# A change to a kernel

A Trainium2 kernel in raw Bass. Each change is traced through the code before it is run; then its result is given, and at the end why.

## The inputs

From the reference program:

~~~python
kernel_name = 'mk_seq_preln_d2_jaxref_r8_3889a9'
~~~

The reference program's inputs, by name, type and shape:

~~~text
L0_attn_x: float32 [4, 512, 256]
L0_attn_w_project: float32 [768, 256]
L0_attn_w_out: float32 [256, 256]
L0_ffn_router_w: float32 [2048, 256]
L0_ffn_router_b: float32 [2048]
L0_ffn_expert_w: float32 [8, 256, 256]
L0_ffn_expert_b: float32 [8, 256]
L1_attn_w_qkv: float32 [3072, 256]
L1_attn_w_proj: float32 [256, 2048]
L1_ffn_gate_W_packed: int32 [2048, 128]
L1_ffn_gate_scales: float32 [2048, 8]
L1_ffn_up_W_packed: int32 [2048, 128]
L1_ffn_up_scales: float32 [2048, 8]
L1_ffn_down_W_packed: int32 [256, 1024]
L1_ffn_down_scales: float32 [256, 64]
~~~

## The kernel

This version passes the check below. Parts that the changes do not touch are left out, as marked.

~~~python
from contextlib import ExitStack
from itertools import chain, islice
import numpy as np
import concourse.bass as bass
from concourse import mybir
F32 = mybir.dt.float32
F32R = mybir.dt.float32r
BF16 = mybir.dt.bfloat16
I32 = mybir.dt.int32
ALU = mybir.AluOpType
ACT = mybir.ActivationFunctionType
AX_X = mybir.AxisListType.X
P = 128
B = 4
S = 512
D = 256
KC = D // P
G = S // P
BANK = 512
# ... lines 20 to 23 left out
    def sb(self, name, shape, dt, side="left"):
        return self.stack.enter_context(self.nc.sbuf_tensor(name, shape, dt, side=side))
    def sem(self, name):
        return self.stack.enter_context(self.nc.semaphore(name))
def reach(eng, sem, value):
    if not (isinstance(value, int) and value <= 0):
        eng.wait_ge(sem, value)
def wait_alone(eng, sem, value, passed):
    eng.wait_ge(sem, value)
    eng.sem_inc(passed, 1)
# ... lines 34 to 61 left out
class Dequant:
# ... lines 63 to 73 left out
    def fetch(self, sp, n, parity, w, s):
        if not isinstance(n, int) or n >= 2:
            wait_alone(sp, self.scaled, n - 1, self.passed_sp)
        sp.dma_start(self.packed[parity], w).then_inc(self.load[parity], 16)
        for k in range(8):
            rows = self.scales[parity][16 * k:16 * (k + 1), :]
            sp.dma_start(rows, s[k:k + 1, :].to_broadcast([16, UC])).then_inc(self.load[parity], 16)
# ... lines 81 to 91 left out
    def weights(self, pool, n, parity, use, w_lo, w_hi):
# ... lines 93 to 95 left out
        wait_alone(pool, self.load[parity], 16 * 9 * (use + 1), passed)
        pool.tensor_copy(self.plane[parity][:, UC // 4:].bitcast(U8), low_bytes).then_inc(self.gathered, 1)
# ... lines 98 to 107 left out
HD0 = D // H0
HG = 4
NG = H0 // HG
HB = 32
STK = 4 * HD0
# ... lines 113 to 123 left out
def max_work(g):
    return [("max", (g, n)) for n in range(10)]
PREPARE = [("xT", 0), ("xT", 1), ("qk", 0), ("qk", 1), ("qk", 2), ("qk", 3)]
START = PREPARE + max_work(0) + max_work(1)[:2] + [("turn", 0)] + max_work(1)[2:]
# ... lines 128 to 138 stand in the diff
    ]
# ... lines 140 to 152 stand in the diff
def layer0_attention(nc, glob, A):
    X, ps, ident, identb = glob["X"], glob["ps"], glob["ident"], glob["identb"]
    passed_dve, passed_pool, passed_sp = glob["passed"]
    scratch_q, scratch_k = glob["scratch_q"], glob["scratch_k"]
    with ExitStack() as stack:
        st = Store(nc, stack)
# ... lines 159 to 167 stand in the diff
        half = st.sb("half0", [P, G], F32)
        xn = st.sb("xn0", [P, G, D], F32)
        xT_hi = st.sb("xT0_hi", [P, KC, S], BF16)
        xT_lo = st.sb("xT0_lo", [P, KC, S], BF16)
        qk_hi = st.sb("qk_hi", [P, 4, S], BF16)
        qk_lo = st.sb("qk_lo", [P, 4, S], BF16)
        qs = st.sb("qs", [SHIFT + 2, H0, S], BF16)
        ks = st.sb("ks", [SHIFT + 2, H0, S], BF16)
        v = st.sb("v0", [P, G, H0, HB], F32)
        bm = st.sb("bm", [P, H0 // 2, 20], F32)
        mx = st.sb("mx", [P, H0, G], F32)
        mt_hi = st.sb("mt_hi", [HG * G, P], BF16)
# ... lines 180 to 187 stand in the diff
        b_part = st.sb("b_part", [2, 3, EQ], BF16)
        quarters = [(w[:, :, :].rearrange("p c (q n) -> p q c n", q=B)) for w in
                    (glob["rw_hi"], glob["rw_lo"], glob["ew_hi"], glob["ew_lo"])]
        b3_q = glob["stage"][:, :, :].rearrange("r m (q n) -> r q m n", q=B)
# ... lines 192 to 196 left out
        load, load_wo = st.sem("load0"), st.sem("load0_wo")
        const, const_v = st.sem("const0"), st.sem("const0v")
        wsplit_hi, wsplit_lo = st.sem("wsplit0_hi"), st.sem("wsplit0_lo")
        s_stat, s_mv, s_rstd = st.sem("stat0"), st.sem("mv0s"), st.sem("rstd0s")
        s_xn, s_xhi, s_xlo, s_qkhi = st.sem("xn0s"), st.sem("xhi0"), st.sem("xlo0"), st.sem("qkhi")
        s_scr, s_stk = st.sem("scr"), [st.sem(f"stack{g}") for g in range(NG)]
        s_work, s_taken, s_mx = st.sem("bank_work"), st.sem("bank_taken"), st.sem("row_max")
# ... lines 204 to 211 stand in the diff
        def st_col(u, n):
            width = S - P * ST_UNITS[u][0]
# ... lines 214 to 225 stand in the diff
            with eng.Fori(1, B - 1) as b:
                batch(b, False, False)
            batch(B - 1, False, True)
        with nc.Block() as block:
            @block.sync
            def _(sp):
                for b in range(B):
                    sp.dma_start(X[:, b, :, :], A["x"][b].rearrange("(g p) d -> p g d", p=P)).then_inc(
                        x_rest if b else x_first, 16)
# ... lines 235 to 244 stand in the diff
                            wait_alone(sp, s_stk[g], STACKED * b, passed_sp)
                    for n, scr in enumerate((scratch_q, scratch_k)):
                        for part, buf in enumerate((qk_hi, qk_lo)):
                            sp.wait_ge(s_taken, qk_work[2 * n + 1] + 1)
                            sp.dma_start(scr[part].rearrange("(m p) t -> p m t", p=P),
                                         buf[:, 2 * n:2 * n + 2, :]).then_inc(s_scr, 16)
                    wait_alone(sp, s_scr, 64 * b + 64, passed_sp)
                def stack_group(b, g):
                    reach(sp, s_st, 6 * (NG * (b - 1) + g + 1))
                    heads = slice(HG * g, HG * (g + 1))
                    for scr, dst, hi_lo_rows in ((scratch_q, qs, ((0, 2), (1, 3))), (scratch_k, ks, ((0, 1), (2, 3)))):
                        for part, rows in enumerate(hi_lo_rows):
                            for r in rows:
                                sp.dma_start(dst[HD0 * r:HD0 * (r + 1), heads, :],
                                             scr[part].rearrange("(h d) t -> d h t", d=HD0)[:, heads, :]
                                             ).then_inc(s_stk[g], 16)
                def shift_group(t, g, turned):
                    for part, (buf, done, count) in enumerate(((mt_hi, s_mthi, t + 1), (mt_lo, s_taken, turned + 1))):
                        sp.wait_ge(done, count)
# ... lines 264 to 271 left out
                def batch(b, first, last):
# ... lines 273 to 279 left out
                    for g, order, n, odd in schedule(b, first, last):
                        work = [x for kind, x in order if kind == "work"]
                        if not (last and g == NG - 1):
                            g_next = (g + 1) % NG
                            shift_group(NG * b + g + 1, g_next, n + work.index(("turn", g_next)))
                        if not last:
                            if g == 0:
                                copy_parts(b + 1, [n + work.index(("qk", m)) for m in range(4)])
                            stack_group(b + 1, g)
                    wait_alone(sp, s_next, NEXT * b + NEXT, passed_sp)
                    if first:
                        wait_alone(sp, rows_set, E + 1, passed_sp)
                    for part in range(3):
                        for m in range(2):
                            sp.dma_start(b3_q[part:part + 1, b, m, :], b_part[m:m + 1, part, :]).then_inc(s_b3, 16)
                all_batches(sp, batch)
                sp.wait_ge(s_b3, 96 * B)
            @block.gpsimd
            def _(pool):
                for e in range(E):
                    pool.memset(glob["stage"][0:4, 0, D * e:D * (e + 1)], -e * ZERO_STEP).then_inc(rows_set, 1)
# ... lines 301 to 314 stand in the diff
                            if n is not None:
                                wait_alone(pool, s_next, NEXT * b + n, passed_pool)
                            ins().then_inc(s_next, 1)
                        return piece
                    r_hi, r_lo, e_hi, e_lo = (q[:, b] for q in quarters)
                    def first():
# ... lines 321 to 327 left out
                    return [
                        first,
# ... lines 330 to 338 left out
                def root(b):
                    wait_alone(pool, s_mv, G * b + G, passed_pool)
                    pool.tensor_scalar(rstd[:, :], mv[:, :, 1], EPS, None, ALU.add).then_inc(s_rstd, 1)
                    wait_alone(pool, s_rstd, 2 * b + 1, passed_pool)
                    pool.tensor_tensor(rstd[:, :], rstd[:, :], half[:, :], ALU.pow).then_inc(s_rstd, 1)
# ... lines 344 to 352 stand in the diff
                    if not last:
                        root(b + 1)
                    for g in range(NG):
                        for u, (kt, heads) in enumerate(ST_UNITS):
                            wait_alone(pool, s_exp, 6 * (NG * b + g) + u + 1, passed_pool)
                            t = pt[kt][:, heads[0]:heads[-1] + 1, 0:P]
                            pool.affine_select(out=t, in_=t, compare_op=ALU.is_ge, fill=0.0, base=0,
                                               pattern=[[0, len(heads)], [1, P]],
                                               channel_multiplier=-1).then_inc(s_msk, 1)
                            if g and u % 2:
                                more()
                all_batches(pool, batch)
            @block.tensor
# ... lines 366 to 374 stand in the diff
                        for a, b_ in ((0, 0), (0, 1), (1, 0)):
                            mm = pe.matmul(out, lhs[a](c), rhs[b_](c), start=(n == 0), stop=(n == 3 * KC - 1))
                            n += 1
                    return mm
                def x_transposed(b, c, out):
                    pe.wait_ge(s_xn, G * b + G)
                    for g in range(G):
                        mm = pe.transpose(out(P, P * g), xn[:, g, P * c:P * (c + 1)], ident[:, :])
                    return mm
# ... lines 384 to 388 left out
                def value_rows(half_, out):
                    for t in (2 * half_, 2 * half_ + 1):
                        mm = three(out(D, D * (t % 2)),
                                   [lambda c: xT_hi[:, c, P * t:P * (t + 1)], lambda c: xT_lo[:, c, P * t:P * (t + 1)]],
                                   [lambda c: w_hi[:, c, 2 * D:], lambda c: w_lo[:, c, 2 * D:]])
                    return mm
                def max_scores(b, g, i, o):
# ... lines 396 to 399 left out
                    while i < 4:
# ... lines 401 to 404 left out
                        pe.matmul(ps[:, o + P * i:o + P * (i + w)], qs[0:SHIFT, h, P * j:P * (j + 1)],
                                  ks[0:SHIFT, h, P * k0:P * (k0 + w)], start=(i == 0), stop=False, skip_group_check=True)
                        i += w
# ... lines 408 to 419 stand in the diff
                    return pe.transpose(out(P)[0:HG * G, :],
                                        mx[:, HG * g:HG * (g + 1), :].rearrange("p h j -> p (h j)"), ident[:, :])
                def work(b, n, parity, kind, arg, ahead, t_next=0):
                    reach(pe, s_taken, n - 1)
                    def out(width=BANK, off=0):
                        return bank(MAXB[parity], width, off)
                    mm = {
                        "xT": lambda: x_transposed(ahead, arg, out),
                        "qk": lambda: queries_keys(ahead, arg, out),
# ... lines 429 to 434 stand in the diff
                def score_unit(b, g, u):
                    kt, heads = ST_UNITS[u]
                    t = NG * b + g
                    if u == 0:
                        pe.wait_ge(s_shift, 32 * t + 32)
                    reach(pe, s_exp, 6 * t + u - 1)
                    for i, h in enumerate(heads):
                        c, w = st_col(u, i)
                        h += HG * g
                        mm = pe.matmul(ps[:, c:c + w], ks[:, h, P * kt:P * (kt + 1)], qs[:, h, P * kt:],
                                       start=True, stop=True, skip_group_check=True)
                    mm.then_inc(s_st, 1)
                def values(b, g, kt, values_taken):
                    t = NG * b + g
                    pe.wait_ge(s_msk, 6 * t + (2, 4, 5, 6)[kt])
                    if kt == 0:
                        reach(pe, s_raw, t)
                        if g == 0:
                            pe.wait_ge(s_taken, values_taken)
                    for h in range(HG):
                        mm = pe.matmul(ps[HB * h:HB * (h + 1), PVB * BANK + P * kt:(PVB + 1) * BANK],
# ... lines 456 to 468 stand in the diff
                        t, i, first_n = NG * b + g, 0, n
                        for kind, arg in order:
# ... lines 471 to 491 stand in the diff
                        act.activation(xT_hi[:, arg, :], bank(MAXB[parity]), ACT.Copy).then_inc(s_xhi, 1)
                    if kind == "qk":
                        act.wait_ge(s_work, n + 1)
# ... lines 495 to 500 stand in the diff
                    t, (kt, heads) = NG * b + g, ST_UNITS[u]
                    act.wait_ge(s_st, 6 * t + u + 1)
                    reach(act, s_pv, G * (t - 1) + kt + 1)
                    c, w = st_col(u, 0)
                    per = BANK // w
                    src = ps[:, c:c + len(heads) // per * BANK].rearrange(
                        "p (h q) -> p h q", h=len(heads))[:, :, 0:w]
                    act.activation(pt[kt][:, heads[0]:heads[-1] + 1, :], src, ACT.Exp).then_inc(s_exp, 1)
                def batch(b, first, last):
                    for g, order, n, odd in schedule(b, first, last):
                        i = 0
                        for kind, arg in order:
                            if kind == "score":
                                exponentials(b, g, arg)
                            elif kind == "work":
                                take(b + 1, n + i, (odd + i) % 2, *arg)
# ... lines 517 to 525 stand in the diff
                    dve.wait_ge(*((x_first, 16) if isinstance(b, int) and b == 0 else (x_rest, 16 * (B - 1))))
                    for g in range(G):
                        dve.bn_stats(stats[:, g, :], X[:, b, g, :]).then_inc(s_stat, 1)
# ... lines 529 to 537 stand in the diff
                dve.wait_ge(wsplit_hi, 1)
                dve.tensor_tensor(w_lo[:, :, :], w_f[:, :, :], w_hi[:, :, :], ALU.subtract).then_inc(wsplit_lo, 1)
                def normalised(b):
                    dve.wait_ge(s_rstd, 2 * b + 2)
                    for g in range(G):
                        dve.tensor_scalar(xn[:, g, :], X[:, b, g, :], mv[:, g, 0:1], rstd[:, g:g + 1],
                                          ALU.subtract, ALU.mult).then_inc(s_xn, 1)
                def take(b, n, parity, kind, arg, ahead, t_next=0):
                    src = bank(MAXB[parity])
                    if kind == "xT":
                        dve.wait_ge(s_xhi, 2 * ahead + arg + 1)
                        ins = dve.tensor_tensor(xT_lo[:, arg, :], src, xT_hi[:, arg, :], ALU.subtract)
                    elif kind == "qk":
                        dve.wait_ge(s_qkhi, 4 * ahead + arg + 1)
                        reach(dve, s_scr, 64 * ahead)
                        ins = dve.scalar_tensor_tensor(qk_lo[:, arg, :], src, (HD0 ** -0.5 if arg < 2 else 1.0),
                                                       qk_hi[:, arg, :], ALU.mult, ALU.subtract)
                    elif kind == "v":
                        dve.wait_ge(s_work, n + 1)
                        ins = dve.tensor_copy(v[:, 2 * arg:2 * arg + 2, :, 0:HD0],
                                              src.rearrange("p (t h d) -> p t h d", t=2, d=HD0))
                    elif kind == "turn":
                        dve.wait_ge(s_work, n + 1)
                        reach(dve, s_shift, 32 * t_next)
                        dve.tensor_scalar(mt_hi[:, :], src[0:HG * G, 0:P], -1.0, None, ALU.mult).then_inc(s_mthi, 1)
# ... lines 563 to 568 stand in the diff
                        ins = dve.tensor_tensor(xr, src.rearrange("p (t n) -> p t n", t=2), xr, ALU.add)
                    else:
                        g, i = arg
                        dve.wait_ge(s_work, n + 1)
                        ins = dve.tensor_reduce(bm[:, 2 * g + i // 5, 4 * (i % 5):4 * (i % 5) + 4],
                                                src.rearrange("p (k q) -> p k q", k=4), AX_X, ALU.max)
                    ins.then_inc(s_taken, 1)
                    if kind == "xT":
                        dve.wait_ge(s_taken, n + 1)
                        dve.sem_inc(s_xlo, 1)
                    if kind == "max" and arg[1] == 9:
                        row_max(arg[0], n)
                def row_max(g, n):
                    pr = slice(2 * g, 2 * g + 2)
                    dve.wait_ge(s_taken, n + 1)
                    m4 = mx[:, HG * g:HG * (g + 1), :].rearrange("p (r h) j -> p r h j", h=2)
                    dve.tensor_reduce(m4[:, :, :, 3], bm[:, pr, 0:8].rearrange("p r (h k) -> p r h k", h=2), AX_X, ALU.max)
                    dve.tensor_reduce(m4[:, :, :, 2], bm[:, pr, 8:16].rearrange("p r (h k) -> p r h k", h=2)[:, :, :, 0:3],
                                      AX_X, ALU.max)
# ... lines 588 to 599 stand in the diff
                def batch(b, first, last):
                    if not last:
                        statistics(b + 1)
                    for g, order, n, odd in schedule(b, first, last):
# ... lines 604 to 620 stand in the diff
def tie_break(e):
    return (4 - e) * STEP
def rstd_ops(pool, mv, rstd, half, s_mv, s_rstd, i, passed):
    wait_alone(pool, s_mv, 4 * i + 4, passed)
# ... lines 625 to 627 left out
def layer0_mixture(nc, glob, A):
    X, ps, ident = glob["X"], glob["ps"], glob["ident"]
    passed_dve, passed_pool, _ = glob["passed"]
    with ExitStack() as stack:
        st = Store(nc, stack)
        rw_hi, rw_lo, ew_hi, ew_lo = (glob[n] for n in ("rw_hi", "rw_lo", "ew_hi", "ew_lo"))
        b3 = glob["stage"][0:4, :, :]
        q_next = st.sb("q_next", [P, KC, NW // B], F32)
        p_next = st.sb("p_next", [P, H1 // B, D], F32)
# ... lines 637 to 657 left out
        load_next, s_next, const = st.sem("load_next1"), st.sem("next1"), st.sem("const1")
# ... lines 659 to 668 left out
        def bank(n, width=BANK, off=0):
            return ps[:, n * BANK + off:n * BANK + off + width]
# ... lines 671 to 680 left out
        with nc.Block() as block:
# ... lines 682 to 691 left out
            def _(pool):
                pool.memset(half[:, :], -0.5).then_inc(const, 1)
                pool.memset(ones4[:, :], 1.0).then_inc(const, 1)
                for e in range(E):
                    pool.tensor_scalar(ties[:, e, :], glob["identb"][:, :], tie_break(e), None, ALU.mult).then_inc(const, 1)
# ... lines 697 to 723 left out
            def _(pe):
                pe.wait_ge(const, 2 + E)
                def products(out, x_hi, x_lo, w_hi, w_lo, cols, bias):
                    pe.matmul(out, ones4[:, :], bias, start=True, stop=False)
                    for c in range(KC):
                        pe.matmul(out, x_hi(c), w_hi[:, c, cols], start=False, stop=False)
                        pe.matmul(out, x_hi(c), w_lo[:, c, cols], start=False, stop=False)
                        mm = pe.matmul(out, x_lo(c), w_hi[:, c, cols], start=False, stop=(c == KC - 1))
# ... lines 732 to 739 left out
                def router(b, n, t):
# ... lines 741 to 749 left out
                    for u in range(NU):
                        pe.wait_ge(s_abs, NU * n + u + 1)
                        for e in (2 * u, 2 * u + 1):
                            mm = pe.matmul(bank(u, D, D * (e % 2)), ties[:, e, :], mag[:, e, :], start=False, stop=True,
                                           skip_group_check=True)
                        mm.then_inc(s_pert, 1)
# ... lines 756 to 774 left out
            def _(act):
                def x_parts(b):
                    reach(act, s_xblo, 4 * b)
                    for c in range(KC):
                        act.wait_ge(s_tp, 2 * b + c + 1)
                        act.activation(xr_hi[:, c, :], bank(c), ACT.Copy).then_inc(s_xhi, 1)
                        act.activation(xf[:, c, :], bank(c), ACT.Copy).then_inc(s_xhi, 1)
                def tile_high(b, n, t):
                    act.wait_ge(s_xhi, 4 * b + 4)
                    reach(act, s_u, NU * (n - 1))
                    act.activation(xb_hi[t % 2][:, :, :], xf[:, :, P * t:P * (t + 1)], ACT.Copy).then_inc(s_xbhi, 1)
                def logits(n, t):
# ... lines 787 to 790 left out
                    for u in range(NU):
# ... lines 792 to 795 left out
                        act.activation(lg[t % 2][:, 2 * u:2 * u + 2, :],
                                       bank(u).rearrange("p (e o) -> p e o", e=2), ACT.Copy).then_inc(s_lg, 1)
# ... lines 798 to 804 left out
                def batch(b, first, last):
                    for t, n, after in tiles(b, last):
# ... lines 807 to 813 left out
                        if t == 0:
                            act.wait_ge(load_next, 32 * b + 32)
                            act.activation(wq_q[0][:, b], q_next[:, :, :], ACT.Copy).then_inc(s_next_hi, 1)
                            act.activation(wp_q[0][:, b], p_next[:, :, :], ACT.Copy).then_inc(s_next_hi, 1)
                all_batches(act, batch)
            @block.vector
            def _(dve):
                dve.wait_ge(const, 2)
# ... lines 822 to 827 left out
                def normalised(b):
                    dve.wait_ge(s_rstd, 2 * b + 2)
                    for j in range(4):
                        dve.tensor_scalar(xn[:, j, :], X[:, b, j, :], mv[:, j, 0:1], rstd[:, j:j + 1],
                                          ALU.subtract, ALU.mult).then_inc(s_xn, 1)
# ... lines 833 to 872 left out
                def weigh(b, n, t):
# ... lines 874 to 876 left out
                    for u in range(NU):
                        dve.wait_ge(s_u, NU * n + u + 1)
                        for e in (0, 1):
                            dve.scalar_tensor_tensor(x, bank(4 + u, D, D * e), c_t[:, 2 * u + e:2 * u + e + 1], x,
                                                     ALU.mult, ALU.add).then_inc(s_c, 1)
# ... lines 882 to 907 left out
def layer1_attention(nc, glob, A):
    X, ps, ident = glob["X"], glob["ps"], glob["ident"]
    passed_dve, passed_pool, passed_sp = glob["passed"]
    with ExitStack() as stack:
        st = Store(nc, stack)
# ... lines 913 to 943 left out
        const = st.sem("const2")
# ... lines 945 to 953 left out
        def bank(n, width=BANK, off=0):
            return ps[:, n * BANK + off:n * BANK + off + width]
# ... lines 956 to 965 left out
        with nc.Block() as block:
# ... lines 967 to 976 left out
            def _(pool):
                pool.memset(half[:, :], -0.5).then_inc(const, 1)
                pool.memset(mask[:, :], -1.0e30).then_inc(const, 1)
                for m in range(P // 8):
                    pool.wait_ge(const, 2 + m)
                    mk = mask[:, :].rearrange("p (b q) -> p b q", q=8)
                    pool.affine_select(out=mk, in_=mk, compare_op=ALU.not_equal, fill=0.0, base=-8 * m,
                                       pattern=[[0, 4], [-1, 8]], channel_multiplier=1).then_inc(const, 1)
                pool.wait_ge(const, 2 + P // 8)
                pool.tensor_scalar(same[:, :], mask[:, 0:8], 0.0, None, ALU.is_ge).then_inc(const, 1)
# ... lines 987 to 993 left out
            def _(pe):
                def three(out, lhs, rhs, chunks, **kw):
                    n = 0
                    for c in range(chunks):
                        for a, b_ in ((0, 0), (0, 1), (1, 0)):
                            mm = pe.matmul(out, lhs[a](c), rhs[b_](c), start=(n == 0), stop=(n == 3 * chunks - 1), **kw)
                            n += 1
                    return mm
                def turn(g):
# ... lines 1003 to 1008 left out
                def queries_keys(g, tiles):
                    pe.wait_ge(s_xhi, 2 * g + 2)
                    pe.wait_ge(s_xlo, 2 * g + 2)
                    for m in tiles:
# ... lines 1013 to 1017 left out
                        three(bank(m % 2),
                              [lambda c: wq_hi[:, c, w:w + P], lambda c: wq_lo[:, c, w:w + P]],
                              [lambda c: xT_hi[:, c, :], lambda c: xT_lo[:, c, :]], KC).then_inc(s_qk, 1)
                def values(g):
                    reach(pe, s_res, 2 * g)
                    for j in range(NB):
                        wv = [w[:, :, :].rearrange("p c (k n) -> p c k n", k=KV)[:, :, :, (HQ + 1) * HD1:]
                              for w in (wq_hi, wq_lo)]
                        three(bank(4 + j).rearrange("p (k n) -> p k n", k=KV),
                              [lambda c: xT_hi[:, c, P * j:P * (j + 1)], lambda c: xT_lo[:, c, P * j:P * (j + 1)]],
                              [lambda c: wv[0][:, c, :, :], lambda c: wv[1][:, c, :, :]], KC).then_inc(s_v, 1)
                def scores(g):
                    pe.wait_ge(s_qklo, NM * g + NM)
                    for j in range(NB):
                        for k in range(KV):
                            for i, (a, b_) in enumerate(((qk_hi, qk_hi), (qk_hi, qk_lo), (qk_lo, qk_hi))):
                                for o in range(OC):
                                    t = P * j + T8 * o
                                    mm = pe.matmul(
# ... lines 1037 to 1040 left out
                        mm.then_inc(s_sc, 1)
                def outputs(g, j):
# ... lines 1043 to 1045 left out
                    for k in range(KV):
                        for o in range(OC):
# ... lines 1048 to 1050 left out
                            mm = pe.matmul(bank(4 + o, P, P * k), v[rows, j, k, :], pT[j % 2][rows, P * k:P * (k + 1)],
                                           start=True, stop=True, skip_group_check=True)
                            if k == KV - 1:
                                mm.then_inc(s_pv, 1)
                def project(g):
# ... lines 1056 to 1058 left out
                    for b in range(B):
                        def o_of(a):
                            return lambda h: a[:, h, P * b:P * (b + 1)]
                        mm = three(bank(4 + b // 2, D, D * (b % 2)), [o_of(oT_hi), o_of(oT_lo)],
                                   [lambda h: wp_hi[:, h, :], lambda h: wp_lo[:, h, :]], H1)
                        if b % 2:
                            mm.then_inc(s_out, 1)
# ... lines 1066 to 1079 left out
            def _(act):
                def x_high(g):
                    for c in range(KC):
                        act.wait_ge(s_tp, 2 * g + c + 1)
                        act.activation(xT_hi[:, c, :].rearrange("p (o b q) -> p b o q", b=B, q=8),
                                       bank(4 + c).rearrange("p (b o q) -> p b o q", b=B, q=8),
                                       ACT.Copy).then_inc(s_xhi, 1)
                def queries_keys_high(g, tiles):
                    for m in tiles:
                        act.wait_ge(s_qk, NM * g + m + 1)
                        act.activation(qk_hi[:, m // (HQ + 1), m % (HQ + 1), :], bank(m % 2),
                                       ACT.Copy).then_inc(s_qkhi, 1)
                def value_rows(g):
                    for j in range(NB):
                        act.wait_ge(s_v, NB * g + j + 1)
                        act.activation(v[:, j, :, :], bank(4 + j).rearrange("p (k n) -> p k n", k=KV),
                                       ACT.Copy).then_inc(s_vev, 1)
# ... lines 1097 to 1100 left out
                def outputs_hi(g, j):
                    n = NB * g + j
                    for o in range(OC):
                        act.wait_ge(s_pv, OC * n + o + 1)
                        act.activation(o_tile(oT_hi, j, o), o_bank(o), ACT.Copy).then_inc(s_ohi, 1)
# ... lines 1106 to 1121 left out
            def _(dve):
# ... lines 1123 to 1145 left out
                def softmax_b(g, j):
# ... lines 1147 to 1151 left out
                    dve.reciprocal(z[:, :], z[:, :]).then_inc(s_smb, 1)
                    yield
                    dve.wait_ge(s_smb, SMB * n + 2)
                    dve.tensor_tensor(f[:, :, :], f[:, :, :], of_four(z), ALU.mult).then_inc(s_smb, 1)
# ... lines 1156 to 1158 left out
                    dve.tensor_tensor(s[:, :, :].rearrange("p h (b q) -> p (h b) q", b=B),
                                      f[:, :, :].rearrange("p h (b o) -> p (h b) o", o=1).to_broadcast(spread),
                                      same[:, :].rearrange("p (o q) -> p o q", o=1).to_broadcast(spread),
                                      ALU.mult).then_inc(s_smb, 1)
# ... lines 1163 to 1186 left out
                def normalised(g):
                    dve.wait_ge(s_rstd, 2 * g + 2)
                    for b in range(B):
                        dve.tensor_scalar(xn[:, b, :], X[:, b, g, :], mv[:, b, 0:1], rstd[:, b:b + 1],
                                          ALU.subtract, ALU.mult).then_inc(s_xn, 1)
# ... lines 1192 to 1201 left out
                dve.wait_ge(const, 3 + P // 8)
# ... lines 1203 to 1230 left out
def layer1_mlp(nc, glob, A):
    X, ps, ident = glob["X"], glob["ps"], glob["ident"]
    passed_dve, passed_pool, passed_sp = glob["passed"]
    with ExitStack() as stack:
        st = Store(nc, stack)
# ... lines 1236 to 1248 left out
        it = [st.sb(f"it_{n}", [P, S], F32) for n in range(2)]
        it_hi = [st.sb(f"it_hi{n}", [P, S], BF16) for n in range(2)]
        it_lo = [st.sb(f"it_lo{n}", [P, S], BF16) for n in range(2)]
        const = st.sem("const3")
# ... lines 1253 to 1256 left out
        def bank(n, width=BANK, off=0):
            return ps[:, n * BANK + off:n * BANK + off + width]
        PAIR = [m % 3 for m in range(MT - 2)] + [0, 2]
# ... lines 1260 to 1265 left out
        with nc.Block() as block:
# ... lines 1267 to 1271 left out
            def _(pool):
                pool.memset(half[:, :], -0.5).then_inc(const, 1)
# ... lines 1274 to 1279 left out
            def _(pe):
                pe.wait_ge(const, 1)
                def turn(b):
# ... lines 1283 to 1288 left out
                def gate_up(b, m):
                    before = [k for k in range(m) if PAIR[k] == PAIR[m]]
                    if before:
                        pe.wait_ge(s_it, MT * b + before[-1] + 1)
                    elif PAIR[m] != XPAIR:
                        reach(pe, s_it, MT * (b - 1) + max(k for k in range(MT) if PAIR[k] == PAIR[m]) + 1)
                    for k in range(2):
                        n = 0
                        for c in range(2):
                            for w, x in ((w_hi, xT_hi), (w_hi, xT_lo), (w_lo, xT_hi)):
                                mm = pe.matmul(bank(2 * PAIR[m] + k), w[k][:, c, P * m:P * (m + 1)], x[:, c, :],
                                               start=(n == 0), stop=(n == 5))
                                n += 1
                        mm.then_inc(s_gu, 1)
                def down(b, m):
# ... lines 1304 to 1308 left out
                    for t in range(4):
                        n = 0
                        for a, w in ((it_hi, w_hi), (it_hi, w_lo), (it_lo, w_hi)):
                            mm = pe.matmul(bank(6 + t // 2, D, D * (t % 2)), a[m % 2][:, P * t:P * (t + 1)],
# ... lines 1313 to 1316 left out
                    mm.then_inc(s_dn, 1)
# ... lines 1318 to 1333 left out
            def _(act):
                def x_high(b):
                    for c in range(2):
                        act.wait_ge(s_tp, 2 * b + c + 1)
                        act.activation(xT_hi[:, c, :], bank(2 * XPAIR + c), ACT.Copy).then_inc(s_xhi, 1)
# ... lines 1339 to 1346 left out
                def high(n, m):
                    act.wait_ge(s_it, n + 1)
                    reach(act, s_dn, n - 1)
                    act.activation(it_hi[m % 2][:, :], it[m % 2][:, :], ACT.Copy).then_inc(s_ihi, 1)
# ... lines 1351 to 1363 left out
            def _(dve):
# ... lines 1365 to 1370 left out
                def normalised(b):
                    dve.wait_ge(s_rstd, 2 * b + 2)
                    for t in range(4):
                        dve.tensor_scalar(xn[:, t, :], X[:, b, t, :], mv[:, t, 0:1], rstd[:, t:t + 1],
                                          ALU.subtract, ALU.mult).then_inc(s_xn, 1)
# ... lines 1376 to 1424 left out
def build(nc, A, out, phases=(1, 2, 3, 4)):
    with ExitStack() as stack:
        st = Store(nc, stack)
        X = st.sb("X", [P, B, G, D], F32)
        ident = st.sb("ident", [P, P], F32)
        identb = st.sb("identb", [P, P], BF16)
        ps = stack.enter_context(nc.psum_tensor("ps", [P, 8 * BANK], F32))
# ... lines 1432 to 1434 left out
        glob = {
# ... lines 1436 to 1440 left out
            "scratch_q": nc.dram_tensor("scratch_q", [2, D, S], BF16, kind="Internal").ap(),
            "scratch_k": nc.dram_tensor("scratch_k", [2, D, S], BF16, kind="Internal").ap(),
        }
        with nc.Block() as block:
            @block.gpsimd
            def _(pool):
                pool.memset(ident[:, :], 0.0).then_inc(made, 1)
                pool.wait_ge(made, 1)
                pool.affine_select(out=ident[:, :], in_=ident[:, :], compare_op=ALU.not_equal, fill=1.0, base=0,
                                   pattern=[[-1, P]], channel_multiplier=1).then_inc(made, 1)
# ... lines 1451 to 1497 left out
def kernel(**inputs):
# ... lines 1499 to 1502 left out
    A = {name: nc.dram_tensor(f"in_{name}", a.shape, mybir.dt.from_np(a.dtype), kind="ExternalInput").ap()
# ... lines 1504 to 1508 left out
~~~

## The check

Each version is built for the chip and then run in the instruction-level simulator with its race detector on. The run must end, and the outputs must be finite and agree with the reference within bounds. A version can fail by a data race, a semaphore race, a deadlock, NaN or inf, wrong values, a read of memory that it has not written, or a refusal by the build. The simulator fills memory that was never written with NaN and refuses most reads of bytes that still belong to an earlier tile. The race detector takes semaphore waits and drains, with what follows from them, as order. Queue order serves between TensorE's matmuls and transposes, except in the row-tile case below; on another engine it does not order a compute instruction's write after an earlier compute instruction's read, whatever the distance. It also counts as data races, when nothing orders them, two engines on one PSUM bank and 32-partition quadrant, reads included; two matmuls from different row tiles of one tiling mode into one bank and quadrant; and two Pool instructions in which different Q7 cores both read or both write the same 16 partitions, the cores being counted from each operand's start partition. A wait on an engine's compute instruction covers its earlier compute instructions. Most reads of SBUF or PSUM bytes last written under another tensor's name are refused, padding included.

## Change 1, to the kernel above

~~~diff
--- before.py
+++ after.py
@@ -128,11 +128,15 @@
 def bank_work(first, last):
     def behind_turn(g, work):
         return work[:1] + [("turn", g)] + work[1:]
-    m = max_work(2)
-    prepared = m[:2] + PREPARE[:2] + m[2:3] + PREPARE[2:4] + m[3:4] + PREPARE[4:] + m[4:5]
-    before = [] if first else [("proj", 0), ("proj", 1)]
+    m, back, proj = max_work(2), [("back", 0), ("back", 1)], [("proj", 0), ("proj", 1)]
+    if last:
+        work = m[:5] + back[:1] + m[5:6] + back[1:] + m[6:8] + proj[:1] + m[8:9] + proj[1:] + m[9:]
+    else:
+        b, p = ([], []) if first else (back, proj)
+        work = (m[:2] + PREPARE[:2] + m[2:3] + PREPARE[2:4] + m[3:4] + b[:1] + PREPARE[4:] + m[4:5] + b[1:] + m[5:7]
+                + p[:1] + m[7:8] + p[1:] + m[8:])
     return [
-        [("v", 0), ("v", 1), ("turn", 1)] + (m + before if last else prepared + before[:1] + m[5:8] + before[1:] + m[8:]),
+        [("v", 0), ("v", 1), ("turn", 1)] + work,
         behind_turn(2, max_work(3)),
         [("turn", 3)] if last else behind_turn(3, max_work(0)),
         [] if last else behind_turn(0, max_work(1)),
@@ -140,13 +144,8 @@
 def in_group(work, den, projects):
     cut = [0] + [round(len(work) * f) for f in (.1, .3, .4, .6, .7, .9, 1)]
     w = [[("work", x) for x in work[a:b]] for a, b in zip(cut, cut[1:])]
-    norm = [("norm", q) for q in range(G)] if den else []
-    if projects:
-        w[1][2:2], w[3][2:2] = norm[:1], norm[3:]
-        w[1], w[2] = w[1] + norm[1:2], w[2] + norm[2:3]
-    else:
-        w[2], w[4] = w[2] + norm[:1], w[4] + norm[3:]
-        w[3] = w[3][:1] + norm[1:2] + w[3][1:] + norm[2:3]
+    at = 1 if projects else 2
+    w[at] = w[at] + [("norm", 0)] * den
     return ([("score", 0)] + w[0] + [("score", 1)] + [("den", 0)] * den + w[1] + [("score", 2)] + w[2]
             + [("score", 3)] + w[3] + [("values", 0), ("score", 4)] + w[4]
             + [("values", 1), ("score", 5)] + w[5] + [("values", 2)] + w[6] + [("values", 3)])
@@ -159,9 +158,8 @@
         w_f = st.sb("w0_f", [P, KC, 3 * D], F32)
         w_hi = st.sb("w0_hi", [P, KC, 3 * D], BF16)
         w_lo = st.sb("w0_lo", [P, KC, 3 * D], BF16)
-        wo = st.sb("wo0", [P, NG, D], F32)
+        wo = st.sb("wo0", [P, KC, D], F32)
         maskneg = st.sb("maskneg", [P, P], BF16)
-        sel = st.sb("sel0", [P, P], F32)
         stats = st.sb("stats0", [P, G, 6], F32)
         mv = st.sb("mv0", [P, G, 2], F32)
         rstd = st.sb("rstd0", [P, G], F32)
@@ -180,8 +178,9 @@
         mt_lo = st.sb("mt_lo", [HG * G, P], BF16)
         pt = [st.sb(f"pt{k}", [P, HG, S - P * k], F32) for k in range(G)]
         o_raw = st.sb("o_raw", [P, S], F32)
-        rec = st.sb("rec0", [P, S], F32)
-        oT = st.sb("oT", [P, NG, S], F32)
+        rec = st.sb("rec0", [P, G, HG], F32)
+        o_norm = st.sb("o_norm", [P, G, D], F32)
+        oT = st.sb("oT", [P, KC, S], F32)
         EQ = EO // B
         w_next = st.sb("w_next0", [P, 2, KC, EQ], F32)
         b_next = st.sb("b_next", [2, EQ], F32)
@@ -204,8 +203,10 @@
         s_mthi, s_shift = st.sem("mthi"), st.sem("shift")
         s_st, s_exp, s_msk, s_pv = st.sem("scoreT"), st.sem("expd"), st.sem("masked"), st.sem("pv0")
         s_raw, s_den, s_rec, s_oT = st.sem("raw0"), st.sem("den0"), st.sem("rec0s"), st.sem("oT0")
+        s_norm = st.sem("norm0")
         MAXB, STB, PVB, SELB = (0, 1), (2, 4), 6, 7
         BATCH_WORK = sum(map(len, bank_work(False, False)))
+        LATE = [("back", 0), ("back", 1), ("proj", 0), ("proj", 1)]
         def bank(n, width=BANK, off=0):
             return ps[:, n * BANK + off:n * BANK + off + width]
         ST_UNITS = [(0, (0, 1)), (0, (2, 3)), (1, (0, 1)), (1, (2, 3)), (2, (0, 1, 2, 3)), (3, (0, 1, 2, 3))]
@@ -214,12 +215,12 @@
             per = BANK // width
             return STB[u % 2] * BANK + (n // per) * BANK + (n % per) * width, width
         def schedule(b, first, last):
-            n = len(START) if first else len(START) - 2 + BATCH_WORK * b
+            n = len(START) if first else len(START) - len(LATE) + BATCH_WORK * b
             odd = len(START) % 2
             for g, work in enumerate(bank_work(first, last)):
                 yield g, in_group(work, not (first and g == 0), g == 0 and not (first or last)), n, odd
                 n, odd = n + len(work), (odd + len(work)) % 2
-        LAST_WORK = len(START) - 2 + BATCH_WORK * (B - 1) + sum(map(len, bank_work(False, True)))
+        LAST_WORK = len(START) - len(LATE) + BATCH_WORK * (B - 1) + sum(map(len, bank_work(False, True)))
         assert BATCH_WORK % 2 == 0, "a batch's work starts in the same bank"
         def all_batches(eng, batch):
             batch(0, True, False)
@@ -235,10 +236,7 @@
                     if b:
                         continue
                     sp.dma_start(w_f[:, :, :], A["w_project"].rearrange("(c p) n -> p c n", p=P)).then_inc(load, 16)
-                sp.wait_ge(const_v, 1)
-                for h in range(HG):
-                    sp.dma_start(wo[HB * h:HB * h + HD0, :, :],
-                                 A["w_out"].rearrange("(g i d) n -> i d g n", i=HG, d=HD0)[h]).then_inc(load_wo, 16)
+                sp.dma_start(wo[:, :, :], A["w_out"].rearrange("(c p) n -> p c n", p=P)).then_inc(load_wo, 16)
                 def copy_parts(b, qk_work):
                     for g in range(NG):
                         if not (isinstance(b, int) and b == 0):
@@ -301,14 +299,9 @@
                 pool.memset(glob["stage"][0:4, 1, :], 0.0).then_inc(rows_set, 1)
                 pool.memset(half[:, :], -0.5).then_inc(const, 1)
                 pool.memset(maskneg[:, :], 0.0).then_inc(const, 1)
-                pool.memset(sel[:, :], 0.0).then_inc(const, 1)
-                pool.wait_ge(const, 3)
+                pool.wait_ge(const, 2)
                 pool.affine_select(out=maskneg[:, :], in_=maskneg[:, :], compare_op=ALU.is_ge, fill=NEG, base=0,
                                    pattern=[[-1, P]], channel_multiplier=1).then_inc(const, 1)
-                pool.affine_select(out=sel[:, :].rearrange("p (h r) -> p h r", r=HB),
-                                   in_=sel[:, :].rearrange("p (h r) -> p h r", r=HB),
-                                   compare_op=ALU.not_equal, fill=1.0, base=-HD0,
-                                   pattern=[[-HB, HG], [0, HB]], channel_multiplier=1).then_inc(const, 1)
                 def split_next(b):
                     def after(n, ins):
                         def piece():
@@ -344,9 +337,9 @@
                 root(0)
                 pool.wait_ge(s_rstd, 2)
                 pool.memset(ks[SHIFT:SHIFT + 2, :, :], 1.0).then_inc(const, 1)
-                pool.wait_ge(const, 6)
+                pool.wait_ge(const, 4)
                 pool.memset(ks[STK:SHIFT, :, :], 0.0).then_inc(const, 1)
-                pool.wait_ge(const, 7)
+                pool.wait_ge(const, 5)
                 pool.memset(qs[STK:SHIFT, :, :], 0.0).then_inc(const, 1)
                 def batch(b, first, last):
                     more = work_between(split_next(b))
@@ -366,9 +359,9 @@
             def _(pe):
                 pe.wait_ge(wsplit_hi, 1)
                 pe.wait_ge(wsplit_lo, 1)
-                pe.wait_ge(const, 5)
-                pe.wait_ge(const_v, 3)
-                pe.wait_ge(load_wo, 16 * HG)
+                pe.wait_ge(const, 3)
+                pe.wait_ge(const_v, 2)
+                pe.wait_ge(load_wo, 16)
                 def three(out, lhs, rhs):
                     n = 0
                     for c in range(KC):
@@ -408,12 +401,17 @@
                         mm = pe.matmul(ps[:, o + P * (i - 1):o + P * i], identb[:, :], maskneg[:, :],
                                        start=False, stop=(i == 4), skip_group_check=True)
                     return mm
+                def heads_back(b, c, out):
+                    pe.wait_ge(s_norm, NG * b + NG)
+                    for q in range(G):
+                        mm = pe.transpose(out(P, P * q), o_norm[:, q, P * c:P * (c + 1)], ident[:, :])
+                    return mm
                 def projection(b, half_, out):
-                    pe.wait_ge(s_oT, NG * b + NG)
+                    pe.wait_ge(s_oT, KC * b + KC)
                     for t in (2 * half_, 2 * half_ + 1):
-                        for g in range(NG):
-                            mm = pe.matmul(out(D, D * (t % 2)), oT[:, g, P * t:P * (t + 1)], wo[:, g, :],
-                                           start=(g == 0), stop=(g == NG - 1))
+                        for c in range(KC):
+                            mm = pe.matmul(out(D, D * (t % 2)), oT[:, c, P * t:P * (t + 1)], wo[:, c, :],
+                                           start=(c == 0), stop=(c == KC - 1))
                     return mm
                 def turn_max(t, g, out):
                     pe.wait_ge(s_mx, t + 1)
@@ -429,6 +427,7 @@
                         "v": lambda: value_rows(arg, out),
                         "max": lambda: max_scores(b if arg[0] >= 2 else ahead, arg[0], arg[1], MAXB[parity] * BANK),
                         "turn": lambda: turn_max(t_next, arg, out),
+                        "back": lambda: heads_back(b - 1, arg, out),
                         "proj": lambda: projection(b - 1, arg, out),
                     }[kind]()
                     mm.then_inc(s_work, 1)
@@ -456,13 +455,15 @@
                                        v[:, kt, HG * g + h, :], pt[kt][:, h, :],
                                        start=(kt == 0), stop=(kt == G - 1), skip_group_check=True)
                     mm.then_inc(s_pv, 1)
-                def denominators(t):
+                def queries_back(t):
                     pe.wait_ge(s_raw, t + 1)
-                    reach(pe, s_rec, G * t)
-                    pe.matmul(bank(SELB), sel[:, :], o_raw[:, :], start=True, stop=True).then_inc(s_den, 1)
+                    reach(pe, s_norm, t)
+                    for q in range(G):
+                        mm = pe.transpose(bank(SELB, P, P * q), o_raw[:, P * q:P * (q + 1)], ident[:, :])
+                    mm.then_inc(s_den, 1)
                 for n, (kind, arg) in enumerate(START):
                     if n == len(PREPARE):
-                        pe.wait_ge(const, 8)
+                        pe.wait_ge(const, 6)
                     work(0, n, n % 2, kind, arg, 0)
                 def batch(b, first, last):
                     for g, order, n, odd in schedule(b, first, last):
@@ -471,21 +472,20 @@
                             if kind == "score":
                                 score_unit(b, g, arg)
                             elif kind == "den":
-                                denominators(t - 1)
+                                queries_back(t - 1)
                             elif kind == "values":
                                 values(b, g, arg, first_n + 2)
                             elif kind == "work":
                                 work(b, n + i, (odd + i) % 2, *arg, b + 1, t + 1)
                                 i += 1
                 all_batches(pe, batch)
-                denominators(NG * B - 1)
-                for t in range(2):
-                    work(B, LAST_WORK + t, (LAST_WORK + t) % 2, "proj", t, None)
+                queries_back(NG * B - 1)
+                for i, (kind, arg) in enumerate(LATE):
+                    work(B, LAST_WORK + i, (LAST_WORK + i) % 2, kind, arg, None)
             @block.scalar
             def _(act):
                 act.wait_ge(load, 16)
                 act.activation(w_hi[:, :, :], w_f[:, :, :], ACT.Copy).then_inc(wsplit_hi, 1)
-                act.wait_ge(const_v, 3)
                 def take(b, n, parity, kind, arg):
                     if kind == "xT":
                         act.wait_ge(s_work, n + 1)
@@ -495,6 +495,9 @@
                         reach(act, s_scr, 64 * b)
                         act.activation(qk_hi[:, arg, :], bank(MAXB[parity]), ACT.Copy,
                                        scale=(HD0 ** -0.5 if arg < 2 else 1.0)).then_inc(s_qkhi, 1)
+                    if kind == "back":
+                        act.wait_ge(s_work, n + 1)
+                        act.activation(oT[:, arg, :], bank(MAXB[parity]), ACT.Copy).then_inc(s_oT, 1)
                 for n, (kind, arg) in enumerate(START):
                     take(0, n, n % 2, kind, arg)
                 def exponentials(b, g, u):
@@ -517,9 +520,11 @@
                                 i += 1
                         t = NG * b + g
                         act.wait_ge(s_pv, G * t + G)
-                        reach(act, s_oT, t)
+                        reach(act, s_den, t)
                         act.activation(o_raw[:, :], bank(PVB), ACT.Copy).then_inc(s_raw, 1)
                 all_batches(act, batch)
+                for i, (kind, arg) in enumerate(LATE):
+                    take(B, LAST_WORK + i, (LAST_WORK + i) % 2, kind, arg)
             @block.vector
             def _(dve):
                 def statistics(b):
@@ -529,9 +534,8 @@
                     for g in range(G):
                         wait_alone(dve, s_stat, G * b + g + 1, passed_dve)
                         dve.bn_aggr(mv[:, g, :], stats[:, g, :]).then_inc(s_mv, 1)
-                dve.memset(wo[:, :, :], 0.0).then_inc(const_v, 1)
                 dve.memset(v[:, :, :, :], 0.0).then_inc(const_v, 1)
-                dve.wait_ge(const_v, 2)
+                dve.wait_ge(const_v, 1)
                 dve.memset(v[:, :, :, HD0:HD0 + 1], 1.0).then_inc(const_v, 1)
                 statistics(0)
                 dve.wait_ge(load, 16)
@@ -563,6 +567,10 @@
                         dve.wait_ge(s_mthi, t_next + 1)
                         ins = dve.scalar_tensor_tensor(mt_lo[:, :], src[0:HG * G, 0:P], -1.0, mt_hi[:, :], ALU.mult,
                                                        ALU.subtract)
+                    elif kind == "back":
+                        dve.wait_ge(s_oT, KC * (b - 1) + arg + 1)
+                        dve.sem_inc(s_taken, 1)
+                        return
                     elif kind == "proj":
                         dve.wait_ge(s_work, n + 1)
                         xr = X[:, b - 1, 2 * arg:2 * arg + 2, :]
@@ -588,12 +596,16 @@
                     dve.tensor_reduce(m4[:, :, :, 1], bm[:, pr, 16:20].rearrange("p r (h k) -> p r h k", h=2), AX_X, ALU.max)
                     dve.tensor_copy(m4[:, :, :, 0], bm[:, pr, 8:16].rearrange("p r (h k) -> p r h k", h=2)[:, :, :, 3])\
                        .then_inc(s_mx, 1)
-                def normalise(t, g, q):
+                def normalise(b, t, g):
                     dve.wait_ge(s_den, t + 1)
-                    dve.reciprocal(rec[:, P * q:P * (q + 1)], bank(SELB, P, P * q)).then_inc(s_rec, 1)
-                    if q == G - 1:
-                        dve.wait_ge(s_rec, G * (t + 1))
-                        dve.tensor_tensor(oT[:, g, :], o_raw[:, :], rec[:, :], ALU.mult).then_inc(s_oT, 1)
+                    o = bank(SELB).rearrange("p (q h r) -> p q h r", q=G, r=HB)
+                    dve.reciprocal(rec[:, :, :], o[:, :, :, HD0]).then_inc(s_rec, 1)
+                    dve.wait_ge(s_rec, t + 1)
+                    reach(dve, s_oT, KC * b)
+                    heads = slice(HG * HD0 * g, HG * HD0 * (g + 1))
+                    dve.tensor_tensor(o_norm[:, :, heads].rearrange("p q (h d) -> p q h d", d=HD0), o[:, :, :, 0:HD0],
+                                      rec[:, :, :].rearrange("p q (h o) -> p q h o", o=1).to_broadcast([P, G, HG, HD0]),
+                                      ALU.mult).then_inc(s_norm, 1)
                 normalised(0)
                 for n, (kind, arg) in enumerate(START):
                     take(0, n, n % 2, kind, arg, 0)
@@ -604,17 +616,16 @@
                         i = 0
                         for kind, arg in order:
                             if kind == "norm":
-                                normalise(NG * b + g - 1, (g - 1) % NG, arg)
+                                normalise(b if g else b - 1, NG * b + g - 1, (g - 1) % NG)
                             elif kind == "work":
                                 take(b, n + i, (odd + i) % 2, *arg, b + 1, NG * b + g + 1)
                                 i += 1
                                 if g == 0 and i == 4 and not last:
                                     normalised(b + 1)
                 all_batches(dve, batch)
-                for q in range(G):
-                    normalise(NG * B - 1, NG - 1, q)
-                for t in range(2):
-                    take(B, LAST_WORK + t, (LAST_WORK + t) % 2, "proj", t, None)
+                normalise(B - 1, NG * B - 1, NG - 1)
+                for i, (kind, arg) in enumerate(LATE):
+                    take(B, LAST_WORK + i, (LAST_WORK + i) % 2, kind, arg, None)
 NU = EO // BANK
 STEP = 1.5 * 2.0 ** -22
 ZERO_STEP = 2.0 ** -100
~~~

### Trace

1. Hunks in order.
- `bank_work` adds `back` items.
- `in_group` reduces four `norm` items per group to one.
- `wo` becomes [P, KC, D]; `sel` goes; `rec` becomes [P, G, HG]; `o_norm` is new; `oT` becomes [P, KC, S].
- `s_norm` and `LATE` are new; `schedule` and `LAST_WORK` subtract 4 instead of 2.
- SP loads `wo` with one DMA and no `const_v` wait.
- Pool drops two `sel` instructions; the `const` counts fall by 2.
- PE gains `heads_back` and `queries_back` (bank 7); `projection` uses KC chunks.
- ACT copies `back` banks to `oT`, and gates `o_raw` on `s_den`.
- DVE drops the `wo` memset, rewrites `normalise`, and answers `back` with a bare `sem_inc(s_taken, 1)`.

2. Work numbering. `START` has 6+10+2+1+8 = 27 items. A middle batch has group 0 = 3+10+6+2+2 = 23, then 11, 11, 11, which is 56. The first has 52, so batch 1 starts at 79 = 27-4+56. Batch 3 starts at 191, and its work is 17+11+1 = 29, so `LAST_WORK` is 220. Parity: 79, 135 and 191 are odd, matching `odd = len(START) % 2`; 220 is even, and 1+29 is even. The counts agree.

3. Constants. Pool: half 1, maskneg 2, wait 2, select 3, ks memset 4, wait 4, ks 5, wait 5, qs 6. PE waits 3 and later 6. `const_v`: v memset 1, ones 2; PE waits 2. `load_wo` gets one 16. All these are reachable. ACT's removed `const_v` wait guarded nothing that its printed instructions touch: ACT writes neither `v` nor `wo`. SP's removed wait existed for the `wo` memset, which is gone, and the single DMA fills every row of `wo`.

4. Layout. Does the mathematics hold? `o_raw` rows are 32h+r, with the denominator at r = HD0. Transposing block q gives bank 7 columns 128q+32h+r, exactly the view "p (q h r)". With HD0 = 16 (H0 = 16, NG = 4), group g fills `o_norm` columns 64g..64g+63. `heads_back` turns 128 of these columns per c into `oT[:, c, :]`, matching "(c p) n" of `w_out`. The layout is right.

5. Operands. The multiply reads one PSUM tensor and `rec` from SBUF, so the one-PSUM-input limit holds. Three free dims at most. Transposes are fp32 into fp32 and stay in one bank. SBUF shrinks: `wo`, `sel`, `rec` and `oT` lose more than `o_norm`'s 4 KiB.

6. Bank 7 and `rec` reuse. `queries_back(t)` waits `s_raw` t+1 and `s_norm` t, so the previous multiply has finished reading bank 7. The next `reciprocal` waits `s_den` t+1, which follows that `s_norm` wait, so overwriting `rec` after the previous read is ordered through PE. `s_rec` t+1 orders the multiply behind the reciprocal. ACT rewrites `o_raw` after `s_den` t. These close.

7. `o_norm` and `oT` reuse. Group 0 of batch b first writes `o_norm` after `reach(dve, s_oT, KC * b)`, which follows ACT's copy, hence PE's transposes. For the last head group the passed value is b-1, the same batch of data. ACT overwrites `oT` after `s_work` n+1, which covers the earlier projections on PE. `projection` waits `s_oT` 2b+2. Closed.

8. Is there a cycle? In a middle group 0 the cuts of 23 are 2, 7, 9, 14, 16, 21, so `norm` follows item 6 and `back` 0 is item 11. PE issues `queries_back` before w[1]; DVE reaches `norm` before `back`. In the last batch cuts of 17 are 2, 5, 7, 10, 12, 15; `norm` follows item 6 and `back` 0 is item 8. No cycle appears.

9. The `back` answer on DVE: `dve.wait_ge(s_oT, ...)`, `dve.sem_inc(s_taken, 1)`, `return`. Other items attach the increment to the instruction: `ins.then_inc(s_taken, 1)`. Can this increment come before that of the item in front? In a middle batch item 10 is `max` 3, a DVE `tensor_reduce`, and item 11 is `back` 0. PE's item n waits only `reach(pe, s_taken, n - 1)`, so for item 11 it requires items through 9, not item 10. ACT then waits `s_work` n+1 and raises `s_oT`. `s_norm` covers DVE only up to `norm`, after item 6. No edge makes the `tensor_reduce` of item 10 complete before `s_oT`.

10. The consequence, counted from the group's start: PE's item 12 waits for 11 takings plus the base. Items 0..9 give 10; the eleventh can be the reduce of item 10 or the bare increment of item 11. Item 12 writes the bank of item 10. If the bare increment counts first, PE overwrites a bank still being read. The last batch repeats this with `max` 4 (item 7) before `back` 0 (item 8).

11. Does queue order save it? The Trainium skill's PSUM page says a sequencer-only increment is not a completion signal, because the sequencer waits only for dispatch of earlier instructions. The kernel's `xT` branch treats it so: `dve.wait_ge(s_taken, n + 1)` stands before `dve.sem_inc(s_xlo, 1)`. The `back` branch has no such wait on `s_taken`. Against this, the check says a wait on an engine's compute instruction covers its earlier compute instructions; if the bare increment counts as such an instruction, the order is granted. Timing also favours the reduce finishing before PE's four transposes and ACT's copy.

12. The tail. `LATE` runs `back` 0, `back` 1, then `proj`. Here two bare increments follow each other, each after its own `s_oT`, and the final `normalise` orders earlier DVE work through `s_norm`. The tail is sound.

13. Weighing. Numbering, layout, space and reuse all close. The one open place is `s_taken`: two increments, one on a completing `tensor_reduce` and one on the sequencer, with no edge between them, and a PE wait that either can meet. In the usual timing the values come out right, so the forecast is a semaphore race reported on `s_taken`, with a pass quite possible if the detector keeps same-engine increments in order.

Verdict before the run: it fails with a semaphore race (chance of passing: 46 in 100).

### Result

The version failed with a semaphore race.

~~~text
SemaphoreRace: DVE (I-3417) increments semaphore 130:bank_taken from 90 to 91 and is not ordered after PE (I-1625)'s wait for it >= 90, which can be met by DVE (I-3413) (incremented it to 90) and also by this update: on hardware the wait may pass after either.
~~~

## Trying a fix

Steps 9 to 11 found it. In batch 1, which starts at 79, I-3413 is work 89 (`max` 3, to 90), I-3417 the bare increment of work 90 (`back` 0, to 91), and PE's I-1625 waits before work 91. The increment needs a wait for `s_taken` at `n`.

~~~diff
--- before.py
+++ after.py
@@ -570,4 +570,5 @@
                     elif kind == "back":
                         dve.wait_ge(s_oT, KC * (b - 1) + arg + 1)
+                        dve.wait_ge(s_taken, n)
                         dve.sem_inc(s_taken, 1)
                         return
~~~

Works 0 to n-1 raise `s_taken` exactly n times, all on DVE ahead of this wait, so it cannot block. It orders the increment to 91 after the increment to 90, in batches 1 to 3 and in the tail alike. No total changes. The remaining risk is a later fault hidden by this one: wrong values from the new layout, or an order between the bare increment and the next instruction's. The traced reuse of banks and buffers closes, so a pass is likely. Chance of passing: 85 in 100.

The patched version passed the check.

The pass confirms that the added wait removes the reported race and that it hid no second fault the check can see; the patched version was not run on a chip. It cures the fault at every `back` item of batches 1 to 3 with one line and gives up no part of the change. In the tail, where step 12 found the order already given, the wait is more than needed.

## Why change 1 failed

The rule that decides here, where each increment is by 1: an increment which a wait for at least a count did not count must be ordered after that wait, or after the increments that the wait counted. The bare `sem_inc` had neither. The Trainium skill's PSUM page gives the ground: a sequencer-only increment does not signal that earlier engine instructions completed. Before the change, each `s_taken` increment in `take` came from `ins.then_inc(s_taken, 1)`, on the DVE instruction itself. On a chip (not run) PE could write the bank that the reduce still reads, so a chip can be harmed.

The trace in hindsight. Steps 9 and 10 decided it, by asking whether the bare increment can come before that of `max` 3 and then by counting; both hold when recounted, as do step 2's starts and step 8's cuts. Step 1 says that the `const` counts fall by 2; Pool's wait before the `maskneg` select falls only from 3 to 2, as step 3 counts it.

The result settles the doubt left open in step 11: an increment issued by the sequencer is not ordered after the unfinished reduce before it. Steps 9 and 10 did not list `("back", 1)`, item 15 behind `max` 4 in a middle batch and item 10 behind `max` 5 in the last. It has the same shape, and the same line of the patched version covers it.

To carry over. When a change answers a shared counting semaphore with a bare `sem_inc` among increments attached to engine instructions, check that it is ordered after each wait that does not count it, or after the increments which that wait counted, since the sequencer does not wait for the earlier instruction to complete. A wait on the preceding count gives that order; an order already there, as in the tail, serves as well.
